# A change to a kernel

A Trainium2 kernel in Tile for eight cores. Each change is traced through the code before it is run; then its result is given, and at the end why.

## The inputs

From the reference program:

~~~python
kernel_name = 'mk_conv_seq_d1_conv_nhwc128_r2_d59a15'
~~~

The reference program's inputs, by name, type and shape, before any split over the cores:

~~~text
x: bfloat16 [32, 32, 32, 64]
L0_conv_ln1_g: bfloat16 [64]
L0_conv_ln1_b: bfloat16 [64]
L0_conv_qkv_w: bfloat16 [64, 192]
L0_conv_qkv_b: bfloat16 [192]
L0_conv_proj_w: bfloat16 [64, 64]
L0_conv_proj_b: bfloat16 [64]
L0_conv_rpb: bfloat16 [225, 4]
L0_conv_ln2_g: bfloat16 [64]
L0_conv_ln2_b: bfloat16 [64]
L0_conv_fc1_w: bfloat16 [64, 256]
L0_conv_fc1_b: bfloat16 [256]
L0_conv_fc2_w: bfloat16 [256, 64]
L0_conv_fc2_b: bfloat16 [64]
~~~

## The kernel

This version passes the check below.

~~~python
import functools
import ml_dtypes
import numpy as np
from concourse import bass, mybir
from concourse.libnrt import (
    PhysicalAddress,
    get_dma_mask_from_physical,
    logical_to_physical_core_id,
)
BF = mybir.dt.bfloat16
F32 = mybir.dt.float32
I32 = mybir.dt.int32
AF = mybir.ActivationFunctionType
ALU = mybir.AluOpType
AX = mybir.AxisListType
ENG = mybir.EngineType
ORDER = """
bn0a DVE; bn0b DVE; c0 DVE; pw0 ACT; wg POOL; W S 1 1; pq PE 0; xn0 DVE; bn1b DVE; qb ACT; pt PE 1; tr0 PE 2;
bn1a DVE; tab ACT; pc PE 3; wqk ACT; pv_ PE 0; tabm POOL; c1 DVE; pw1 ACT; xt0 DVE; W S 1 3; k0 PE 1;
xn1 DVE; bv ACT; q0 PE 2; wv ACT; v0 PE 0; ke0 ACT; ve0 ACT; bn2b DVE; W S 1 1; tr1 PE 3; bn2a DVE; xt1 DVE;
m00 ACT; c2 DVE; W S 1 1; pb PE 1; q1 PE 0; bfin ACT; m01 DVE; k1 PE 3; pw2 ACT; xn2 DVE; v1 PE 1; qe1 ACT;
ke1 ACT; s01 PE 0; bn3b DVE; m11 POOL; ve1 ACT; m10 DVE; tr2 PE 2; xt2 DVE; e01 ACT; s00 PE 1; xb0 POOL;
k2 PE 0; bn3a DVE; c3 DVE; q2 PE 3; s10 PE 0; e00 ACT; ke2 DVE; pw3 POOL; v2 PE 1; qe2 DVE; e10 ACT;
pv0 PE 2 0; m20 DVE; m21 DVE; rz0 DVE; s11 PE 1; xn3 POOL; ve2 ACT; s21 PE 0; on0 DVE; e11 ACT; tr3 PE 3;
xb1 POOL; xt3 DVE; ot0 PE 1; pv1 PE 0 2; e21 ACT; w1g POOL; k3 PE 3; oc0 ACT; s20 PE 1; rz1 DVE; on1 DVE;
ke3 ACT; xb2 POOL; q3 PE 1; p1 PE 3; e20 ACT; qe3 DVE; xb3 POOL; ot1 PE 0; rs0 PE 2; m31 DVE; w1c ACT;
pv2 PE 1 3; m30 POOL; oc1 ACT; b20b DVE; rs1 PE 0; b20a DVE; d0 DVE; px0 POOL; s30 PE 0; rz2 DVE; b21a DVE;
s31 PE 1; b21b DVE; d1 DVE; e30 ACT; on2 DVE; xh0 DVE; e31 ACT; v3 PE 1; ot2 PE 3; tt0 PE 2; TBL ACT;
px1 POOL; oc2 DVE; ht0 DVE; rs2 PE 3; xh1 DVE; f101 PE 0; f100 PE 1; b22a DVE; ve3 ACT; tt1 PE 2; b22b DVE;
pv3 PE 0 1; g010 ACT; d2 DVE; ht1 DVE; px2 POOL; g011 ACT; rz3 DVE; rf00 PE 2; g000 ACT; f110 PE 0; fl DVE;
f2000 PE; g001 ACT; f2010 PE; on3 DVE; f111 PE 1; g10 ACT; fi00 DVE; xh2 DVE; flp PE 0; rf1 PE 1; ot3 PE 2;
g11 ACT; flc DVE; oc3 DVE; f210 PE; tt2 PE 3; ht2 ACT; f211 PE; rs3 PE 0; IF IF; fi1 DVE; b23a DVE;
f120 PE 0; b23b DVE; g20 ACT; f121 PE 1; d3 DVE; rf01 PE 2; n30 DVE; n31 DVE; f2001 PE; f2011 PE; g21 ACT;
n32 DVE; n33 DVE; n34 DVE; n35 DVE; rf2 PE 3; n36 DVE; f220 PE; fi01 DVE; xh3 DVE; f221 PE; tt3 PE 2;
fi2 DVE; ht3 DVE; rf30 PE 3; f130 PE 0; g300 ACT; f131 PE 1; rf31 PE 2; g310 ACT; f2300 PE; f2310 PE;
g301 ACT; f2301 PE; fi30 DVE; g311 ACT; f2311 PE; fi31 DVE
""".replace("\n", " ").split(";")
EPS = 1e-5
NEG = -1.0e9
def input_shard_spec():
    return {"x": (("core_a", "core_b", "hbm"), None, None, None)}
def _consts():
    ident = np.eye(128, dtype=np.float32)
    fwd = np.zeros((128, 128), np.float32)
    for cp in range(2):
        for s in range(2):
            for v in range(4):
                for r in range(8):
                    h = (8 * v + r + 4) % 32
                    fwd[(cp * 2 + s) * 32 + h, ((v * 2 + s) * 2 + cp) * 8 + r] = 1.0
    pa = np.zeros((128, 128), np.float32)
    pb = np.zeros((128, 128), np.float32)
    for u in range(2):
        for c in range(8):
            for r in range(8):
                row = u * 64 + c * 8 + r
                col = ((c % 4) * 2 + c // 4) * 2 + u
                pa[row, col * 8 + r] = 1.0
                hi = 0 if r >= 4 else 1
                pb[row, (hi * 16 + col) * 4 + r % 4] = 1.0
    dup = np.zeros((128, 128), np.float32)
    for j in range(2):
        for k in range(64):
            dup[64 * j + k, k] = dup[64 * j + k, 64 + k] = 1.0
    cen = np.zeros((128, 128), np.float32)
    for u in range(2):
        cen[64 * u:64 * u + 64, 64 * u:64 * u + 64] = np.eye(64) - 1.0 / 64
    sel = np.zeros((128, 8, 8, 8), np.float32)
    for rq in range(8):
        for c in range(8):
            for r in range(8):
                sel[(7 - c) * 15 + rq + 7 - r, rq, c, r] = 1.0
    qm = np.zeros((128, 2), np.float32)
    s = (np.arange(128) // 16) % 2
    qm[:, 0] = s == 0
    qm[:, 1] = s == 1
    mk = np.zeros((2, 8, 8, 2, 2, 8, 8), np.float32)
    i = np.arange(8) >= 4
    dif = i[:, None] != i[None, :]
    for cm in range(2):
        for rm in range(2):
            cd = dif[None, :, None, :, None] & bool(cm)
            rd = dif[None, None, :, None, :] & bool(rm)
            mk[:, :, :, cm, rm] = np.where(cd | rd, NEG, 0.0)
    return [("cen", cen), ("fwd", fwd), ("qm", qm), ("dup", dup), ("mk", mk.reshape(128, 256)),
            ("sel", sel.reshape(128, 512)), ("pa", pa), ("pb", pb), ("ident", ident)]
def kernel(tc, ins, outs):
    nc = tc.nc
    PE, DVE, ACT, POOL, SP = nc.tensor, nc.vector, nc.scalar, nc.gpsimd, nc.sync
    x = ins["x"]
    out = outs[0]
    def dram(name):
        return ins["L0_conv_" + name]
    def vec(name, pattern):
        a = dram(name)
        a = a[:, :] if len(a.shape) == 2 else a[:]
        return bass.AP(a.tensor, a.offset, pattern)
    def before(first, second):
        tc.add_manual_dep(second.ins, first.ins.name,
                          mybir.DependencyInfo(mybir.DependencyClass.NoSync, mybir.DependencyReason.DATA),
                          reason="engine order")
    with (
        tc.sbuf_pool(name="cst", bufs=1) as cst,
        tc.psum_pool(name="ps", bufs=1) as psS,
        tc.psum_pool(name="pa", bufs=1) as psA,
    ):
        parts = _consts()
        blob = np.concatenate([p for _, p in parts], axis=1).astype(ml_dtypes.bfloat16)
        cdram = nc.inline_tensor(blob, name="cdram")
        groups = [("cen", "fwd", "qm"), ("dup", "mk", "sel"), ("pa", "pb", "ident")]
        C, cdma, o = {}, [], 0
        for g in groups:
            n = sum(p.shape[1] for nm, p in parts if nm in g)
            t = cst.tile([128, n], BF, name="k_" + g[0])
            cdma.append((t, o, n))
            k = 0
            for nm, p in parts:
                if nm in g:
                    C[nm] = t[:, k:k + p.shape[1]]
                    k += p.shape[1]
            o += n
        def load_const(eng, i):
            t, o_, n_ = cdma[i]
            eng.dma_start(out=t[:], in_=cdram[:, o_:o_ + n_])
        zz = cst.tile([128, 512], BF, name="zz")
        DVE.memset(zz[:], 0.0)
        ACT.preload_act_table_set("natural_log_exp_and_others")
        xs = [cst.tile([128, 2, 4, 64], BF, name=f"xs{n}") for n in range(4)]
        xp = [cst.tile([128, 2, 4, 64], BF, name=f"xp{n}") for n in range(4)]
        qkvw = cst.tile([128, 192], BF, name="qkvw")
        colb = cst.tile([128, 4], BF, name="colb")
        rows = cst.tile([1, 512], BF, name="rows")
        T0 = cst.tile([120, 32], BF, name="T0")
        wpb = cst.tile([128, 2, 64], BF, name="wpb")
        w1 = cst.tile([128, 256], BF, name="w1")
        w2 = cst.tile([128, 2, 64], BF, name="w2")
        b2c = cst.tile([128, 64], BF, name="b2c")
        ones = cst.tile([1, 128], BF, name="ones")
        DVE.memset(ones[:], 1.0)
        eps64 = cst.tile([128, 1], F32, name="eps64")
        DVE.memset(eps64[:], 64 * EPS)
        oneb = cst.tile([128, 1], BF, name="oneb")
        DVE.memset(oneb[:], 1.0)
        mhalf = cst.tile([128, 1], F32, name="mhalf")
        DVE.memset(mhalf[:], -0.5)
        wqk = cst.tile([128, 2, 2, 2, 32], BF, name="wqk")
        DVE.memset(wqk[:], 0.0)
        wv = cst.tile([128, 2, 64], BF, name="wv")
        DVE.memset(wv[:], 0.0)
        POOL.memset(wpb[:], 0.0)
        vt = [cst.tile([128, 4, 2, 4, 17], BF, name=f"vt{n}") for n in range(4)]
        def load_xs(eng, n, cp, s):
            w0 = (8 * n + 4 + 4 * cp) % 32
            eng.dma_start(out=xs[n][64 * cp + 32 * s:64 * cp + 32 * s + 32].rearrange("p u c k -> p u (c k)"),
                          in_=x[2 * s:2 * s + 2, :, w0:w0 + 4, :].rearrange("u h w c -> h u (w c)"))
        def load_xp(eng, n, cp):
            w0 = (8 * n + 4 + 4 * cp) % 32
            eng.dma_start(out=xp[n][64 * cp:64 * cp + 64].rearrange("p s c k -> p s (c k)"),
                          in_=x[:, :, w0:w0 + 4, :].rearrange("(s u) h w c -> (u h) s (w c)", s=2))
        for cp in range(2):
            for s in range(2):
                load_xs(SP, 0, cp, s)
        POOL.dma_start(out=colb[:, 0:1], in_=vec("ln1_g", [[0, 2], [1, 64], [1, 1]]))
        POOL.dma_start(out=colb[:, 1:2], in_=vec("ln1_b", [[0, 2], [1, 64], [1, 1]]))
        POOL.dma_start(out=rows[0:1, 0:192], in_=vec("qkv_b", [[192, 1], [1, 192]]))
        POOL.dma_start(out=T0[:], in_=vec("rpb", [[4, 8], [60, 15], [1, 32]]))
        SP.dma_start(out=qkvw[:], in_=vec("qkv_w", [[0, 2], [192, 64], [1, 192]]))
        load_const(SP, 0)
        load_const(SP, 1)
        for n in (1, 2):
            for cp in range(2):
                for s in range(2):
                    load_xs(SP, n, cp, s)
        load_const(SP, 2)
        for s in range(2):
            SP.dma_start(out=wpb[64 * s:64 * s + 64, s, :], in_=dram("proj_w")[:, :])
        SP.dma_start(out=rows[0:1, 192:256], in_=vec("proj_b", [[64, 1], [1, 64]]))
        for cp in range(2):
            for s in range(2):
                load_xs(SP, 3, cp, s)
        for cp in range(2):
            load_xp(SP, 0, cp)
        SP.dma_start(out=w1[:], in_=vec("fc1_w", [[0, 2], [256, 64], [1, 256]]))
        SP.dma_start(out=colb[:, 2:3], in_=vec("ln2_g", [[0, 2], [1, 64], [1, 1]]))
        SP.dma_start(out=colb[:, 3:4], in_=vec("ln2_b", [[0, 2], [1, 64], [1, 1]]))
        SP.dma_start(out=rows[0:1, 256:512], in_=vec("fc1_b", [[256, 1], [1, 256]]))
        for n in (1, 2):
            for cp in range(2):
                load_xp(SP, n, cp)
        SP.dma_start(out=w2[:], in_=dram("fc2_w")[:, :].rearrange("(t f) c -> f t c", t=2))
        SP.dma_start(out=b2c[:], in_=vec("fc2_b", [[0, 128], [1, 64]]))
        for cp in range(2):
            load_xp(SP, 3, cp)
        for n in range(4):
            POOL.memset(vt[n][:, :, :, :, 16:17], 1.0)
        def warm(n):
            pw = psS.tile([128, 2, 512], F32, name="pw", tag="S0")
            for _ in range(n):
                PE.matmul(pw[:, 0], lhsT=zz[:, 0:128], rhs=zz[:], start=True, stop=True)
        R = {}
        def tA(slot, shape, dt, nm):
            return psA.tile(shape, dt, name=nm, tag=f"A{slot}")
        def tS(slot, shape, dt, nm):
            return psS.tile(shape, dt, name=nm, tag=f"S{slot}")
        names = [step.split() for step in ORDER]
        pos = {w[0]: i for i, w in enumerate(names) if w[0] != "W"}
        reader = {"rs": "xh", "tt": "ht", "ot": "oc", "rf": "fi"}
        busy = {"A": set(), "S": set()}
        live = set()
        after = [w[0] for w in names[pos["IF"]:]]
        for w in names[:pos["IF"]]:
            key, last = w[0], None
            if key[:2] in reader and key[2:].isdigit():
                last = reader[key[:2]] + key[2:]
            elif key[:2] == "f1":
                last = "g" + key[2:]
            if last and any(k.startswith(last) for k in after):
                busy["S" if key[:2] == "f1" else "A"].add(int(w[2]))
                live.add(key)
        freeA = min(set(range(4)) - busy["A"])
        freeS = min(set(range(2)) - busy["S"])
        replaying = [False]
        def own(key, kind, sl, shape, dt, nm):
            if replaying[0] and key in live:
                return R[key]
            sl = (freeS if kind == "S" else freeA) if replaying[0] else sl[0]
            R[key] = (tS if kind == "S" else tA)(sl, shape, dt, nm)
            return R[key]
        colf = cst.tile([128, 4], F32, name="colf")
        qm = cst.tile([128, 2], F32, name="qm")
        qb = cst.tile([128, 1], F32, name="qb")
        qm4 = cst.tile([128, 2], F32, name="qm4")
        qbm = cst.tile([128, 2], F32, name="qbm")
        DIRECT = (0,)
        nt = [cst.tile([128, 8], F32, name=f"nt{i}") for i in range(2)]
        tab = cst.tile([128, 2, 2, 2, 64], BF, name="tab")
        wg = cst.tile([128, 192], BF, name="wg")
        bfin = cst.tile([128, 64], BF, name="bfin")
        w1g = cst.tile([128, 256], BF, name="w1g")
        w1c = cst.tile([128, 256], BF, name="w1c")
        b1c = cst.tile([128, 2], F32, name="b1c")
        bv = cst.tile([64, 1], BF, name="bv")
        rzall = cst.tile([128, 4, 2, 16], F32, name="rzall")
        def per_unit(shape, nm, dt=BF):
            return [cst.tile(shape, dt, name=f"{nm}{n}") for n in range(4)]
        XTs = per_unit([128, 16, 4, 8], "XT")
        OTs = per_unit([128, 16, 32], "OT")
        xns = per_unit([128, 4, 2, 64], "xn")
        Qts = per_unit([128, 2, 512], "Qt")
        Qfs = per_unit([128, 512], "Qf")
        Kts = per_unit([128, 512], "Kt")
        PTs = per_unit([128, 2, 2, 4, 2, 64], "PT")
        Ons = per_unit([128, 4, 2, 4, 16], "On")
        xb = per_unit([128, 2, 4, 64], "xb")
        xhs = per_unit([128, 4, 2, 64], "xh")
        HTs = per_unit([128, 4, 128], "HT")
        Gs = per_unit([128, 2, 2, 4, 128], "G")
        fins = per_unit([128, 2, 4, 64], "fin")
        sts = [per_unit([128, 4, 6], f"st{k}", F32) for k in range(2)]
        small = [[per_unit([128, 8], f"sm{k}{i}", F32) for i in range(3)] for k in range(2)]
        def s_wg(e, sl):
            POOL.tensor_copy(out=colf[:, 0:1], in_=colb[:, 0:1])
            POOL.tensor_tensor(out=wg[:], in0=qkvw[:], in1=colf[:, 0:1].broadcast_to([128, 192]), op=ALU.mult)
            POOL.tensor_copy(out=qm[:], in_=C["qm"])
            POOL.tensor_scalar(out=qm4[:], in0=qm[:], scalar1=0.25, scalar2=None, op0=ALU.mult)
        def s_pc(e, sl):
            R["pc"] = tA(sl[0], [128, 512], F32, "pc")
            PE.matmul(R["pc"][:, 0:192], lhsT=C["cen"], rhs=wg[:], start=True, stop=True)
        def s_wqk(e, sl):
            for u in range(2):
                us = slice(64 * u, 64 * u + 64)
                ACT.mul(wqk[us, :, :, u, :], R["pc"][us, 0:128].rearrange("p (k j c) -> p k j c", k=2, j=2), 8.0)
        def s_wv(e, sl):
            for u in range(2):
                us = slice(64 * u, 64 * u + 64)
                ACT.mul(wv[us, u, :], R["pc"][us, 128:192], 8.0)
        def s_pq(e, sl):
            pq = R["pq"] = tA(sl[0], [128, 512], F32, "pq")
            for j in range(2):
                for u in range(2):
                    o_ = slice(64 * j + 32 * u, 64 * j + 32 * u + 32)
                    PE.matmul(pq[o_, 0:1], lhsT=qkvw[0:64, 32 * j:32 * j + 32], rhs=colb[0:64, 1:2],
                              start=True, stop=False)
                    PE.matmul(pq[o_, 0:1], lhsT=rows[0:1, 32 * j:32 * j + 32], rhs=ones[0:1, 0:1],
                              start=False, stop=True)
        def s_qb(e, sl):
            ACT.mul(qb[:], R["pq"][:, 0:1], 0.25)
            for h2 in range(2):
                ACT.mul(qbm[:, h2:h2 + 1], R["pq"][:, 0:1], qm4[:, h2:h2 + 1])
        def s_pt(e, sl):
            pt = R["pt"] = tA(sl[0], [128, 8, 32], F32, "pt")
            for rq in range(8):
                for u in range(2):
                    PE.matmul(pt[64 * u:64 * u + 64, rq, :], lhsT=C["sel"][0:120, 64 * rq:64 * rq + 64],
                              rhs=T0[:], start=True, stop=True)
        def s_tab(e, sl):
            for j in range(2):
                ACT.copy(tab[64 * j:64 * j + 64, 0, 0].rearrange("p h (c r) -> p h c r", c=8),
                         R["pt"][64 * j:64 * j + 64].rearrange("p r (c h) -> p h c r", h=4)[:, 2 * j:2 * j + 2])
        def s_tabm(e, sl):
            for cm, rm in ((0, 1), (1, 0), (1, 1)):
                POOL.tensor_tensor(
                    out=tab[:, cm, rm], in0=tab[:, 0, 0],
                    in1=C["mk"][:, (cm * 2 + rm) * 64:(cm * 2 + rm + 1) * 64].unsqueeze(1).broadcast_to([128, 2, 64]),
                    op=ALU.add,
                )
        def s_pv_(e, sl):
            p = R["pv_"] = tA(sl[0], [128, 512], F32, "pv_")
            PE.matmul(p[0:64, 0:1], lhsT=qkvw[0:64, 128:192], rhs=colb[0:64, 1:2], start=True, stop=False)
            PE.matmul(p[0:64, 0:1], lhsT=rows[0:1, 128:192], rhs=ones[0:1, 0:1], start=False, stop=True)
        def s_bv(e, sl):
            ACT.copy(bv[:], R["pv_"][0:64, 0:1])
        def s_pb(e, sl):
            p = R["pb"] = tA(sl[0], [128, 512], F32, "pb")
            PE.matmul(p[:, 0:64], lhsT=bv[:].broadcast_to([64, 128]), rhs=wpb[0:64, 0, :], start=True, stop=False)
            PE.matmul(p[:, 0:64], lhsT=ones[:], rhs=rows[0:1, 192:256], start=False, stop=True)
        def s_bfin(e, sl):
            ACT.copy(bfin[:], R["pb"][:, 0:64])
        def s_w1g(e, sl):
            POOL.tensor_copy(out=colf[:, 2:3], in_=colb[:, 2:3])
            POOL.tensor_tensor(out=w1g[:], in0=w1[:], in1=colf[:, 2:3].broadcast_to([128, 256]), op=ALU.mult)
        def s_p1(e, sl):
            p1 = R["p1"] = tA(sl[0], [128, 512], F32, "p1")
            PE.matmul(p1[:, 0:256], lhsT=C["cen"], rhs=w1g[:], start=True, stop=True)
            for t in range(2):
                PE.matmul(p1[:, 256 + t:257 + t], lhsT=w1[0:64, 128 * t:128 * t + 128], rhs=colb[0:64, 3:4],
                          start=True, stop=False)
                PE.matmul(p1[:, 256 + t:257 + t], lhsT=rows[0:1, 256 + 128 * t:384 + 128 * t], rhs=ones[0:1, 0:1],
                          start=False, stop=True)
        def s_w1c(e, sl):
            ACT.mul(w1c[:], R["p1"][:, 0:256], 8.0)
            ACT.copy(b1c[:], R["p1"][:, 256:258])
        def m2(st):
            return st[:].rearrange("p c (g t) -> p c g t", t=3)[:, :, :, 2]
        def rstd(e, st, sm):
            vv, lg, rs = sm
            if e == "ACT":
                ACT.activation(lg[:].rearrange("p (c g) -> p c g", g=2), m2(st), AF.Ln, bias=eps64[:])
                ACT.activation(rs[:], lg[:], AF.Exp, scale=-0.5)
            else:
                POOL.tensor_tensor(out=rs[:], in0=vv[:], in1=mhalf[:].broadcast_to([128, 8]), op=ALU.pow)
        def addeps(st, sm):
            DVE.tensor_scalar(out=sm[0][:].rearrange("p (c g) -> p c g", g=2), in0=m2(st), scalar1=64 * EPS,
                              scalar2=None, op0=ALU.add)
        def sm_of(k, n):
            return [small[k][i][n] for i in range(3)]
        def copy(e, out_, in_):
            if e == "DVE":
                DVE.tensor_copy(out=out_.bitcast(I32), in_=in_.bitcast(I32))
            else:
                ACT.copy(out_, in_)
        def u_bn(n, half, e, sl):
            for c in range(2 * half, 2 * half + 2):
                DVE.bn_stats(out=sts[0][n][:, c, :], in_=xs[n][:, :, c, :].rearrange("p u k -> p k u"))
        def u_xn(n, e, sl):
            eng = POOL if e == "POOL" else DVE
            eng.tensor_tensor(out=xns[n][:].rearrange("p c u k -> p u c k"), in0=xs[n][:],
                              in1=small[0][2][n][:].rearrange("p (c u) -> p u c", u=2).unsqueeze(3)
                              .broadcast_to([128, 2, 4, 64]), op=ALU.mult)
        def u_tr(n, e, sl):
            p = R["tr", n] = tA(sl[0], [128, 4, 128], BF, "ptr")
            for c in range(4):
                PE.transpose(p[:, c, :], xns[n][:, c].rearrange("p a k -> p (a k)"), C["fwd"])
        def u_xt(n, e, sl):
            copy(e, XTs[n][:], R["tr", n][:].rearrange("q c (w r) -> q w c r", r=8))
        def qkmm(n, k, e, sl):
            p = R["qk"[k], n] = tA(sl[0], [128, 512], F32, "pqk")
            PE.matmul(p[:], lhsT=wqk[:, k].rearrange("p a b c -> p (a b c)"),
                      rhs=XTs[n][:].rearrange("q w c r -> q (w c r)"), start=True, stop=True)
        def u_qe(n, e, sl):
            if e == "ACT":
                ACT.activation(Qfs[n][:], R["q", n][:], AF.Identity, bias=qb[:], scale=0.25)
            else:
                DVE.tensor_scalar(out=Qfs[n][:], in0=R["q", n][:], scalar1=0.25, scalar2=qb[:], op0=ALU.mult,
                                  op1=ALU.add)
        def u_m(n, h2, e, sl):
            if n in DIRECT:
                if e == "ACT":
                    ACT.activation(Qts[n][:, h2, :], R["q", n][:], AF.Identity, bias=qbm[:, h2:h2 + 1],
                                   scale=qm4[:, h2:h2 + 1])
                else:
                    DVE.tensor_scalar(out=Qts[n][:, h2, :], in0=R["q", n][:], scalar1=qm4[:, h2:h2 + 1],
                                      scalar2=qbm[:, h2:h2 + 1], op0=ALU.mult, op1=ALU.add)
            elif e == "DVE":
                DVE.tensor_scalar(out=Qts[n][:, h2, :], in0=Qfs[n][:], scalar1=qm[:, h2:h2 + 1], scalar2=None,
                                  op0=ALU.mult)
            else:
                POOL.tensor_tensor(out=Qts[n][:, h2, :], in0=Qfs[n][:], in1=qm[:, h2:h2 + 1].broadcast_to([128, 512]),
                                   op=ALU.mult)
        def u_ke(n, e, sl):
            if e == "ACT":
                ACT.copy(Kts[n][:], R["k", n][:])
            else:
                DVE.tensor_copy(out=Kts[n][:], in_=R["k", n][:])
        def u_v(n, e, sl):
            p = R["v", n] = tA(sl[0], [128, 4, 2, 64], F32, "pV")
            for v in range(4):
                PE.matmul(p[:, v].rearrange("p u k -> p (u k)"),
                          lhsT=XTs[n][:, 4 * v:4 * v + 4].rearrange("q w c r -> q (w c r)"),
                          rhs=wv[:].rearrange("p u k -> p (u k)"), start=True, stop=True)
        def u_ve(n, e, sl):
            o_ = vt[n][:, :, :, :, 0:16].rearrange("p v u h d -> p (v u) h d")
            i_ = R["v", n][:].rearrange("p v u (h d) -> p (v u) h d", h=4)
            if e == "ACT":
                ACT.copy(o_, i_)
            else:
                DVE.tensor_copy(out=o_, in_=i_)
        def u_s(n, u, e, sl):
            cm = 1 if n == 3 else 0
            S = R["s", n, u] = tS(sl[0], [128, 2, 4, 128], F32, "S")
            for rm, vs in ((0, slice(0, 3)), (1, slice(3, 4))):
                for j in range(2):
                    js = slice(64 * j, 64 * j + 64)
                    nv = 3 if rm == 0 else 1
                    PE.matmul(S[:, j, vs, :], lhsT=C["dup"][js, :],
                              rhs=tab[js, cm, rm].rearrange("p h q -> p (h q)").unsqueeze(1)
                              .broadcast_to([64, nv, 128]),
                              start=(rm == 0), stop=False)
            for v in range(4):
                for s in range(2):
                    for j in range(2):
                        r0 = 64 * j + 32 * u
                        wsl = slice((2 * v + s) * 64, (2 * v + s) * 64 + 64)
                        PE.matmul(S[64 * s:64 * s + 64, j, v, :], lhsT=Kts[n][r0:r0 + 32, wsl],
                                  rhs=Qts[n][r0:r0 + 32, :, wsl], start=False, stop=(v == 3))
        def u_e(n, u, e, sl):
            ACT.activation(PTs[n][:, u].rearrange("p j v h q -> p (j v h q)"),
                           R["s", n, u][:].rearrange("p j v k -> p (j v k)"), AF.Exp)
        def u_pv(n, e, sl):
            if replaying[0]:
                t = tS(freeS, [128, 2, 512], F32, "Oslow")
                O = R["o", n] = [t[:, s, 0:272].rearrange("p (v h d) -> p v h d", v=4, h=4) for s in range(2)]
            else:
                O = R["o", n] = [tA(sl[s], [128, 4, 4, 17], F32, f"O{s}")[:] for s in range(2)]
            for v in range(4):
                for h in range(4):
                    for u in range(2):
                        for s in range(2):
                            ss = slice(64 * s, 64 * s + 64)
                            PE.matmul(O[s][64 * u:64 * u + 64, v, h, :], lhsT=PTs[n][ss, u, h // 2, v, h % 2, :],
                                      rhs=vt[n][ss, v, u, h, :], start=True, stop=True)
        def u_rz(n, e, sl):
            for s in range(2):
                DVE.reciprocal(out=rzall[:, n, s].rearrange("p (v h) -> p v h", v=4).unsqueeze(3),
                               in_=R["o", n][s][:, :, :, 16:17])
        def u_on(n, e, sl):
            O = R["o", n]
            rz = [rzall[:, n, s].rearrange("p (v h) -> p v h", v=4).unsqueeze(3) for s in range(2)]
            for s in range(2):
                DVE.tensor_tensor(out=Ons[n][:, :, s], in0=O[s][:, :, :, 0:16],
                                  in1=rz[s].broadcast_to([128, 4, 4, 16]), op=ALU.mult)
        def u_ot(n, e, sl):
            pO = own(f"ot{n}", "A", sl, [128, 16, 32], BF, "pO")
            for v in range(4):
                src = Ons[n][:, v].rearrange("p s h d -> p (s h d)")
                if v < 3:
                    PE.transpose(pO[:, :, 8 * v + 4:8 * v + 12], src, C["pa"])
                else:
                    dst = pO[:]
                    dst = bass.AP(dst.tensor, dst.offset, [list(dst.ap[0]), [28, 2], [32, 16], [1, 4]])
                    PE.transpose(dst, src, C["pb"])
        def u_oc(n, e, sl):
            copy(e, OTs[n][:], R[f"ot{n}"][:])
        def u_xb(n, e, sl):
            POOL.tensor_tensor(out=xb[n][:].rearrange("p s c k -> p (s c) k"),
                               in0=xp[n][:].rearrange("p s c k -> p (s c) k"),
                               in1=bfin[:].unsqueeze(1).broadcast_to([128, 8, 64]), op=ALU.add)
        def half(s):
            return slice(0, 2) if s is None else slice(s, s + 1)
        def resid(n, close, sl, nm, s=None):
            m = 2 if s is None else 1
            pp = own(nm, "A", sl, [128, m, 4, 64], F32, "pp")
            PE.matmul(pp[:].rearrange("p s c k -> p (s c k)"), lhsT=C["ident"],
                      rhs=xb[n][:, half(s)].rearrange("p s c k -> p (s c k)"), start=True, stop=False)
            for c in range(4):
                PE.matmul(pp[:, :, c, :], lhsT=OTs[n][:, 4 * c:4 * c + 4].rearrange("q a h -> q (a h)"),
                          rhs=wpb[:, half(s)].rearrange("p s k -> p (s k)"), start=False, stop=close and c == 3)
        def newton(n, k, e, sl):
            va, ya, yb = (small[1][i][n] for i in range(3))
            t0, t1 = nt
            if k == 0:
                DVE.tensor_scalar(out=ya[:].bitcast(I32), in0=va[:].bitcast(I32), scalar1=-0.5,
                                  scalar2=float(0x5F375A86), op0=ALU.mult, op1=ALU.add)
            else:
                y, yn = (ya, ya) if k < 4 else (ya, yb)
                if k % 3 == 1:
                    DVE.scalar_tensor_tensor(out=t0[:], in0=va[:], scalar=-0.5, in1=y[:], op0=ALU.mult, op1=ALU.mult)
                elif k % 3 == 2:
                    DVE.tensor_tensor(out=t1[:], in0=t0[:], in1=y[:], op=ALU.mult)
                else:
                    DVE.scalar_tensor_tensor(out=yn[:], in0=t1[:], scalar=1.5, in1=y[:], op0=ALU.add, op1=ALU.mult)
        def u_b2(n, half, e, sl):
            for c in range(2 * half, 2 * half + 2):
                DVE.bn_stats(out=sts[1][n][:, c, :], in_=R[f"rs{n}"][:, :, c, :].rearrange("p s k -> p k s"))
        def u_xh(n, e, sl):
            DVE.tensor_tensor(out=xhs[n][:].rearrange("p c s k -> p s c k"), in0=R[f"rs{n}"][:],
                              in1=small[1][2][n][:].rearrange("p (c s) -> p s c", s=2).unsqueeze(3)
                              .broadcast_to([128, 2, 4, 64]), op=ALU.mult)
        def u_tt(n, e, sl):
            p = own(f"tt{n}", "A", sl, [128, 4, 128], BF, "ptr2")
            for c in range(4):
                PE.transpose(p[:, c, :], xhs[n][:, c].rearrange("p u k -> p (u k)"), C["ident"])
        def u_ht(n, e, sl):
            copy(e, HTs[n][:], R[f"tt{n}"][:])
        def u_f1(n, t, e, sl):
            pg = own(f"f1{n}{t}", "S", sl, [128, 2, 512], F32, "pg")
            for s in range(2):
                ss = slice(64 * s, 64 * s + 64)
                PE.matmul(pg[:, s], lhsT=w1c[ss, 128 * t:128 * t + 128],
                          rhs=HTs[n][ss].rearrange("p c k -> p (c k)"), start=True, stop=True)
        def u_g(n, t, e, sl, s=None):
            ACT.activation(Gs[n][:, t, half(s)].rearrange("p s c k -> p (s c k)"),
                           R[f"f1{n}{t}"][:, half(s)].rearrange("p s k -> p (s k)"), AF.Gelu_apprx_tanh,
                           bias=b1c[:, t:t + 1])
        def u_f2(n, t, e, sl, s=None):
            ks = (0, 1) if s is None else (s,)
            rf = R[f"rf{n}" if s is None else f"rf{n}{s}"]
            for c in range(4):
                for i, k in enumerate(ks):
                    PE.matmul(rf[:, i, c, :], lhsT=Gs[n][:, t, k, c, :], rhs=w2[:, t, :], start=False,
                              stop=(c == 3 and k == ks[-1] and t == 1))
        def u_fi(n, e, sl, s=None):
            m = 8 if s is None else 4
            rf = R[f"rf{n}" if s is None else f"rf{n}{s}"]
            DVE.tensor_tensor(out=fins[n][:, half(s)].rearrange("p s c k -> p (s c) k"),
                              in0=rf[:].rearrange("p s c k -> p (s c) k"),
                              in1=b2c[:].unsqueeze(1).broadcast_to([128, m, 64]), op=ALU.add)
        def s_TBL(e, sl):
            ACT.preload_act_table_set("gelu_apprx_tanh_and_others")
        fl = {nm: cst.tile(sh, dt, name="fl_" + nm) for nm, sh, dt in
              (("a", [128, 128], F32), ("b", [128, 128], BF), ("c", [128, 1], BF), ("i", [1, 1], I32))}
        def s_fl(e, sl):
            f = rzall[:].rearrange("p a b c -> p (a b c)")
            DVE.tensor_scalar(out=fl["a"][:], in0=f, scalar1=1e-20, scalar2=None, op0=ALU.is_ge)
            DVE.scalar_tensor_tensor(out=fl["b"][:], in0=f, scalar=1e20, in1=fl["a"][:], op0=ALU.is_le, op1=ALU.mult,
                                     accum_out=fl["c"][:])
        def s_flp(e, sl):
            p = R["flp"] = tA(sl[0], [1, 1], F32, "pf")
            PE.matmul(p[:], lhsT=oneb[:], rhs=fl["c"][:], start=True, stop=True)
        def s_flc(e, sl):
            DVE.tensor_copy(out=fl["i"][:], in_=R["flp"][:])
        def slow_table():
            tabT = cst.tile([128, 2, 2, 2, 128], BF, name="tabT")
            p = tA(freeA, [128, 8, 128], BF, "pT")
            for i in range(8):
                for j in range(2):
                    PE.transpose(p[64 * j:64 * j + 64, i, :], tab[:, i // 4, i // 2 % 2, i % 2, :], C["ident"])
            DVE.tensor_copy(out=tabT[:].rearrange("p a b c k -> p (a b c) k"), in_=p[:])
            return tabT
        slow = {nm: cst.tile(sh, dt, name="slow_" + nm) for nm, sh, dt in
                (("m", [128, 8], F32), ("d", [128, 8, 64], F32), ("P", [128, 8, 64], BF))}
        def slow_softmax(n, u, j, tabT):
            cm = 1 if n == 3 else 0
            r0 = 64 * j + 32 * u
            js = slice(64 * j, 64 * j + 64)
            S = tA(freeA, [128, 4, 2, 64], F32, "Sq")
            for rm, vs in ((0, slice(0, 3)), (1, slice(3, 4))):
                nv = 3 if rm == 0 else 1
                PE.matmul(S[:, vs], lhsT=C["dup"][js, :],
                          rhs=tabT[js, cm, rm, :, js].unsqueeze(1).broadcast_to([64, nv, 2, 64]),
                          start=(rm == 0), stop=False)
            for v in range(4):
                for s in range(2):
                    wsl = slice((2 * v + s) * 64, (2 * v + s) * 64 + 64)
                    for h2 in range(2):
                        PE.matmul(S[64 * s:64 * s + 64, v, h2, :], lhsT=Qts[n][r0:r0 + 32, h2, wsl],
                                  rhs=Kts[n][r0:r0 + 32, wsl], start=False, stop=(v == 3 and h2 == 1))
            Sv = S[:].rearrange("p v h k -> p (v h) k")
            DVE.tensor_reduce(out=slow["m"][:], in_=Sv, op=ALU.max, axis=AX.X)
            DVE.tensor_tensor(out=slow["d"][:], in0=Sv, in1=slow["m"][:].unsqueeze(2).broadcast_to([128, 8, 64]),
                              op=ALU.subtract)
            ACT.activation(slow["P"][:], slow["d"][:], AF.Exp)
            p = tA(freeA, [128, 8, 128], BF, "pT")
            for i in range(8):
                for s in range(2):
                    PE.transpose(p[64 * s:64 * s + 64, i, :], slow["P"][:, i, :], C["ident"])
            for s in range(2):
                ss = slice(64 * s, 64 * s + 64)
                DVE.tensor_copy(out=PTs[n][ss, u, j].rearrange("p v h q -> p (v h) q"), in_=p[ss, :, ss])
        def s_W(e, sl):
            pw = tA(sl[0], [128, 512], F32, "pw") if e == "A" else tS(sl[0], [128, 2, 512], F32, "pw")[:, 0]
            for _ in range(sl[1]):
                PE.matmul(pw[:, :] if e == "A" else pw, lhsT=zz[:, 0:128], rhs=zz[:], start=True, stop=True)
        def safe_path():
            replaying[0] = True
            tabT = slow_table()
            for n in range(4):
                for u in range(2):
                    for j in range(2):
                        slow_softmax(n, u, j, tabT)
                redo(n, ("pv", "rz", "on", "ot", "oc", "rs", "b2", "d", "px", "n3", "xh", "tt", "ht"))
            ACT.preload_act_table_set("gelu_apprx_tanh_and_others")
            for n in range(4):
                redo(n, ("f1", "g", "rf", "f2", "fi"))
            replaying[0] = False
        def finish():
            for nm, e, *sl in names[pos["IF"] + 1:]:
                F[nm](e, [int(k) for k in sl])
        def redo(n, kinds):
            for nm, e, *sl in names[:pos["IF"]]:
                if any(nm[:len(k)] == k and nm[len(k):len(k) + 1] == str(n) or nm[:2] == k == f"n{n}" for k in kinds):
                    F[nm](e, [int(k) for k in sl])
        F = {}
        for nm in ("wg", "pc", "wqk", "wv", "pq", "qb", "pt", "tab", "tabm", "pv_", "bv", "pb", "bfin", "w1g", "p1",
                   "w1c", "TBL", "W", "fl", "flp", "flc"):
            F[nm] = locals()["s_" + nm]
        part = functools.partial
        for n in range(4):
            for nm in ("xn", "tr", "xt", "qe", "ke", "v", "ve", "pv", "rz", "on", "ot", "oc", "xb", "xh", "tt", "ht", "fi"):
                F[f"{nm}{n}"] = part(locals()["u_" + nm], n)
            for nm in ("m", "s", "e", "f1", "g", "f2"):
                for k in range(2):
                    F[f"{nm}{n}{k}"] = part(locals()["u_" + nm], n, k)
            for s in range(2):
                F[f"fi{n}{s}"] = part(u_fi, n, s=s)
                F[f"rf{n}{s}"] = part(lambda n_, s_, e, sl: resid(n_, False, sl, f"rf{n_}{s_}", s_), n, s)
                for t in range(2):
                    F[f"g{n}{t}{s}"] = part(u_g, n, t, s=s)
                    F[f"f2{n}{t}{s}"] = part(u_f2, n, t, s=s)
            for k in range(2):
                F[f"bn{n}{'ab'[k]}"] = part(u_bn, n, k)
                F[f"b2{n}{'ab'[k]}"] = part(u_b2, n, k)
            F[f"q{n}"] = part(qkmm, n, 0)
            F[f"k{n}"] = part(qkmm, n, 1)
            F[f"c{n}"] = part(lambda n_, e, sl: addeps(sts[0][n_], sm_of(0, n_)), n)
            F[f"d{n}"] = part(lambda n_, e, sl: addeps(sts[1][n_], sm_of(1, n_)), n)
            F[f"pw{n}"] = part(lambda n_, e, sl: rstd(e, sts[0][n_], sm_of(0, n_)), n)
            for k in range(7):
                F[f"n{n}{k}"] = part(newton, n, k)
            F[f"px{n}"] = part(lambda n_, e, sl: rstd(e, sts[1][n_], sm_of(1, n_)), n)
            F[f"rs{n}"] = part(lambda n_, e, sl: resid(n_, True, sl, f"rs{n_}"), n)
            F[f"rf{n}"] = part(lambda n_, e, sl: resid(n_, False, sl, f"rf{n_}"), n)
        with tc.manual_schedule(engines={ENG.PE, ENG.DVE, ENG.Activation, ENG.Pool}):
            warm(9)
            for nm, e, *sl in names[:pos["IF"]]:
                F[nm](e, [int(k) for k in sl])
            rv = nc.values_load(fl["i"][0:1, 0:1], engines={ENG.PE, ENG.DVE, ENG.Activation, ENG.Pool},
                                min_val=0, max_val=16384)
            with tc.If(rv < 16384, preferred_fallthrough_block=False) as cmp:
                saved = dict(R)
                safe_path()
                finish()
                R.clear()
                R.update(saved)
            with cmp.Else():
                finish()
        pieces = [(int(w[0][2]), int(w[0][3]) if w[0][3:] else None) for w in names if w[0][:2] == "fi"]
        units = list(dict.fromkeys(n for n, _ in pieces))
        rbufs = [cst.tile([128, 8, 256 if s is not None else 512], BF, name=f"rbuf{i}")
                 for i, (_, s) in enumerate(pieces)]
        def store(src, b0, n, s):
            m = src.shape[1]
            src = src.rearrange("p r (s k) -> p r s k", k=256)
            for cp in range(2):
                w0 = (8 * n + 4 * cp + 4) % 32
                dst = out[:, :, w0:w0 + 4, :].rearrange("(r s u) h w c -> (u h) r s (w c)", u=2, s=2)
                SP.dma_start(out=dst[:, b0:b0 + m, half(s)].rearrange("p r s k -> p (r s) k") if s is None
                             else dst[:, b0:b0 + m, s],
                             in_=src[64 * cp:64 * cp + 64].rearrange("p r s k -> p (r s) k"))
        def fin(n, s=None):
            return fins[n][:, half(s)].rearrange("p s c k -> p (s c k)")
        with tc.collective(replica_groups=[list(range(8))], shared_outs=[r[:] for r in rbufs],
                           sems=len(pieces)) as cc:
            for arm in tc.SwitchCoreId([ENG.Pool, ENG.SP], n=128):
                me = int(arm) % 128
                lg = arm.logical
                rank = lg % 8
                root = logical_to_physical_core_id(lg - rank, arm.node_id_4)
                if rank == 0:
                    cc.wait_entry_barrier(synchronizes=[r[:] for r in rbufs])
                    tot = 0
                    for r in range(1, 8):
                        src = logical_to_physical_core_id(lg - rank + r, arm.node_id_4)
                        tot += bin(get_dma_mask_from_physical(src, root)).count("1")
                    store(fin(units[0]).unsqueeze(1), 0, units[0], None)
                    for i, (n, s) in enumerate(pieces):
                        if n == units[-1] and s != 1:
                            store(fin(n).unsqueeze(1), 0, n, None)
                        cc.wait_inc(cc.sems[i], tot, acquire=[rbufs[i][:]])
                        store(rbufs[i][:, 1:8, :], 1, n, s)
                        if n in units[1:-1] and s != 0:
                            store(fin(n).unsqueeze(1), 0, n, None)
                else:
                    pa = PhysicalAddress.from_phys(root, node_id=arm.node_id_4)
                    for i, (n, s) in enumerate(pieces):
                        cc.remote_dma(rbufs[i][:, rank, :], fin(n, s),
                                      remote_sem=cc.sems[i], pid=pa.pnc, routing_id=pa.rid,
                                      dma_engine_mask=get_dma_mask_from_physical(me, root))
~~~

## The check

Each version is built for the chip and then run in the instruction-level simulator with its race detector on. The run must end, and the outputs must be finite and agree with the reference within bounds. A version can fail by a data race, a semaphore race, a deadlock, NaN or inf, wrong values, a read of memory that it has not written, or a refusal by the build. The simulator fills memory that was never written with NaN and refuses most reads of bytes that still belong to an earlier tile. Tile gives a tile its slot at its first write; tiles of one tag take their slots in the order in which the code first writes them, while other ready work may be reordered; a deadlock over slots is found when the kernel is built.

## Change 1, to the kernel above

~~~diff
--- before.py
+++ after.py
@@ -15,25 +15,25 @@
 AX = mybir.AxisListType
 ENG = mybir.EngineType
 ORDER = """
-bn0a DVE; bn0b DVE; c0 DVE; pw0 ACT; wg POOL; W S 1 1; pq PE 0; xn0 DVE; bn1b DVE; qb ACT; pt PE 1; tr0 PE 2;
-bn1a DVE; tab ACT; pc PE 3; wqk ACT; pv_ PE 0; tabm POOL; c1 DVE; pw1 ACT; xt0 DVE; W S 1 3; k0 PE 1;
-xn1 DVE; bv ACT; q0 PE 2; wv ACT; v0 PE 0; ke0 ACT; ve0 ACT; bn2b DVE; W S 1 1; tr1 PE 3; bn2a DVE; xt1 DVE;
-m00 ACT; c2 DVE; W S 1 1; pb PE 1; q1 PE 0; bfin ACT; m01 DVE; k1 PE 3; pw2 ACT; xn2 DVE; v1 PE 1; qe1 ACT;
-ke1 ACT; s01 PE 0; bn3b DVE; m11 POOL; ve1 ACT; m10 DVE; tr2 PE 2; xt2 DVE; e01 ACT; s00 PE 1; xb0 POOL;
-k2 PE 0; bn3a DVE; c3 DVE; q2 PE 3; s10 PE 0; e00 ACT; ke2 DVE; pw3 POOL; v2 PE 1; qe2 DVE; e10 ACT;
-pv0 PE 2 0; m20 DVE; m21 DVE; rz0 DVE; s11 PE 1; xn3 POOL; ve2 ACT; s21 PE 0; on0 DVE; e11 ACT; tr3 PE 3;
-xb1 POOL; xt3 DVE; ot0 PE 1; pv1 PE 0 2; e21 ACT; w1g POOL; k3 PE 3; oc0 ACT; s20 PE 1; rz1 DVE; on1 DVE;
-ke3 ACT; xb2 POOL; q3 PE 1; p1 PE 3; e20 ACT; qe3 DVE; xb3 POOL; ot1 PE 0; rs0 PE 2; m31 DVE; w1c ACT;
-pv2 PE 1 3; m30 POOL; oc1 ACT; b20b DVE; rs1 PE 0; b20a DVE; d0 DVE; px0 POOL; s30 PE 0; rz2 DVE; b21a DVE;
-s31 PE 1; b21b DVE; d1 DVE; e30 ACT; on2 DVE; xh0 DVE; e31 ACT; v3 PE 1; ot2 PE 3; tt0 PE 2; TBL ACT;
-px1 POOL; oc2 DVE; ht0 DVE; rs2 PE 3; xh1 DVE; f101 PE 0; f100 PE 1; b22a DVE; ve3 ACT; tt1 PE 2; b22b DVE;
-pv3 PE 0 1; g010 ACT; d2 DVE; ht1 DVE; px2 POOL; g011 ACT; rz3 DVE; rf00 PE 2; g000 ACT; f110 PE 0; fl DVE;
-f2000 PE; g001 ACT; f2010 PE; on3 DVE; f111 PE 1; g10 ACT; fi00 DVE; xh2 DVE; flp PE 0; rf1 PE 1; ot3 PE 2;
-g11 ACT; flc DVE; oc3 DVE; f210 PE; tt2 PE 3; ht2 ACT; f211 PE; rs3 PE 0; IF IF; fi1 DVE; b23a DVE;
-f120 PE 0; b23b DVE; g20 ACT; f121 PE 1; d3 DVE; rf01 PE 2; n30 DVE; n31 DVE; f2001 PE; f2011 PE; g21 ACT;
-n32 DVE; n33 DVE; n34 DVE; n35 DVE; rf2 PE 3; n36 DVE; f220 PE; fi01 DVE; xh3 DVE; f221 PE; tt3 PE 2;
-fi2 DVE; ht3 DVE; rf30 PE 3; f130 PE 0; g300 ACT; f131 PE 1; rf31 PE 2; g310 ACT; f2300 PE; f2310 PE;
-g301 ACT; f2301 PE; fi30 DVE; g311 ACT; f2311 PE; fi31 DVE
+bn0b DVE; bn0a DVE; c0 DVE; pw0 ACT; wg POOL; xn0 DVE; W S 1 1; pv_ PE 0; bv ACT; pq PE 1; pt PE 2; bn1b DVE;
+qb ACT; tab ACT; pc PE 3; bn1a DVE; tr0 PE 0; c1 DVE; tabm POOL; wv ACT; pw1 ACT; xt0 DVE; xn1 DVE; W S 1 3;
+v0 PE 1; wqk ACT; ve0 ACT; W S 1 1; k0 PE 2; bn2a DVE; q0 PE 3; ke0 ACT; bn2b DVE; tr1 PE 0; xt1 DVE;
+m00 ACT; c2 DVE; W S 1 1; pb PE 1; bfin ACT; v1 PE 2; pw2 ACT; m01 DVE; q1 PE 0; xn2 DVE; k1 PE 1; ve1 ACT;
+ke1 ACT; s01 PE 0; bn3b DVE; tr2 PE 3; bn3a DVE; qe1 ACT; xt2 DVE; s00 PE 1; e01 ACT; m11 DVE; xb0 POOL;
+c3 DVE; v2 PE 2; e00 ACT; q2 PE 1; m10 DVE; ve2 DVE; k2 PE 0; pw3 POOL; s11 PE 0; ke2 DVE; qe2 ACT;
+pv0 PE 3 2; m21 DVE; e11 ACT; m20 DVE; s10 PE 1; xn3 POOL; rz0 DVE; on0 DVE; s20 PE 0; e10 ACT; tr3 PE 0;
+xb1 POOL; xt3 DVE; ot0 PE 1; pv1 PE 2 3; e20 ACT; xb2 POOL; q3 PE 0; rz1 DVE; oc0 ACT; qe3 ACT; s21 PE 1;
+on1 DVE; xb3 POOL; k3 PE 1; v3 PE 0; e21 ACT; ke3 DVE; ot1 PE 2; rs0 PE 3; ve3 ACT; m31 POOL; oc1 DVE;
+pv2 PE 1 2; xr0 ACT; m30 DVE; b20a DVE; s31 PE 0; w1g POOL; b20b DVE; d0 DVE; rz2 DVE; px0 ACT; rs1 PE 0;
+xc0 POOL; e31 ACT; on2 DVE; b21b DVE; s30 PE 1; xr1 ACT; xh0 DVE; ot2 PE 1; e30 ACT; oc2 DVE; xc1 POOL;
+p1 PE 2; tt0 PE 3; b21a DVE; w1c ACT; ht0 DVE; rs2 PE 1; d1 DVE; pv3 PE 2 3; TBL ACT; b22a DVE; px1 POOL;
+f101 PE 0; b22b DVE; rz3 DVE; d2 DVE; g010 ACT; f100 PE 1; on3 DVE; g000 ACT; px2 POOL; ot3 PE 2; xh1 DVE;
+xr2 ACT; oc3 DVE; f2000 PE 3; tt1 PE 0; g011 ACT; f2010 PE; rs3 PE 2; fl DVE; ht1 DVE; xc2 POOL; g001 ACT;
+flp PE 0; fi00 DVE; f110 PE 0; b23a DVE; xr3 ACT; flc DVE; g10 ACT; f111 PE 1; b23b DVE; f2001 PE 3; xh2 DVE;
+xc3 POOL; f2011 PE; d3 DVE; g11 ACT; IF IF; n30 DVE; fi01 DVE; tt2 PE 0; n31 DVE; f210 PE 1; ht2 DVE;
+f211 PE; n32 DVE; f120 PE 0; n33 DVE; n34 DVE; n35 DVE; n36 DVE; g20 ACT; f121 PE 1; fi1 DVE; xh3 DVE;
+g21 ACT; W A 0 5; tt3 PE 0; f220 PE 1; ht3 DVE; f221 PE; f130 PE 0; f131 PE 1; fi2 DVE; g30 ACT; g31 ACT;
+W A 0 4; f230 PE 0; f231 PE; fi3 DVE
 """.replace("\n", " ").split(";")
 EPS = 1e-5
 NEG = -1.0e9
@@ -214,6 +214,8 @@
                 last = reader[key[:2]] + key[2:]
             elif key[:2] == "f1":
                 last = "g" + key[2:]
+            elif key[:2] == "f2" and len(w) > 2:
+                key, last = "rf" + key[2] + key[4:], "fi" + key[2] + key[4:]
             if last and any(k.startswith(last) for k in after):
                 busy["S" if key[:2] == "f1" else "A"].add(int(w[2]))
                 live.add(key)
@@ -231,7 +233,8 @@
         qb = cst.tile([128, 1], F32, name="qb")
         qm4 = cst.tile([128, 2], F32, name="qm4")
         qbm = cst.tile([128, 2], F32, name="qbm")
-        DIRECT = (0,)
+        DIRECT = tuple(n for n in range(4) if f"qe{n}" not in pos)
+        COPY = tuple(n for n in range(4) if f"xr{n}" in pos)
         nt = [cst.tile([128, 8], F32, name=f"nt{i}") for i in range(2)]
         tab = cst.tile([128, 2, 2, 2, 64], BF, name="tab")
         wg = cst.tile([128, 192], BF, name="wg")
@@ -252,6 +255,8 @@
         PTs = per_unit([128, 2, 2, 4, 2, 64], "PT")
         Ons = per_unit([128, 4, 2, 4, 16], "On")
         xb = per_unit([128, 2, 4, 64], "xb")
+        xr = per_unit([128, 2, 4, 64], "xr")
+        xrb = per_unit([128, 2, 4, 64], "xrb")
         xhs = per_unit([128, 4, 2, 64], "xh")
         HTs = per_unit([128, 4, 128], "HT")
         Gs = per_unit([128, 2, 2, 4, 128], "G")
@@ -512,19 +517,31 @@
             ACT.activation(Gs[n][:, t, half(s)].rearrange("p s c k -> p (s c k)"),
                            R[f"f1{n}{t}"][:, half(s)].rearrange("p s k -> p (s k)"), AF.Gelu_apprx_tanh,
                            bias=b1c[:, t:t + 1])
+        def u_xr(n, e, sl):
+            copy(e, xr[n][:].rearrange("p s c k -> p (s c k)"), R[f"rs{n}"][:].rearrange("p s c k -> p (s c k)"))
+        def u_xc(n, e, sl):
+            POOL.tensor_tensor(out=xrb[n][:].rearrange("p s c k -> p (s c) k"),
+                               in0=xr[n][:].rearrange("p s c k -> p (s c) k"),
+                               in1=b2c[:].unsqueeze(1).broadcast_to([128, 8, 64]), op=ALU.add)
         def u_f2(n, t, e, sl, s=None):
             ks = (0, 1) if s is None else (s,)
-            rf = R[f"rf{n}" if s is None else f"rf{n}{s}"]
+            key = f"rf{n}" if s is None else f"rf{n}{s}"
+            first = n in COPY and t == 0
+            if first:
+                own(key, "A", sl, [128, len(ks), 4, 64], F32, "pf2")
             for c in range(4):
                 for i, k in enumerate(ks):
-                    PE.matmul(rf[:, i, c, :], lhsT=Gs[n][:, t, k, c, :], rhs=w2[:, t, :], start=False,
-                              stop=(c == 3 and k == ks[-1] and t == 1))
+                    PE.matmul(R[key][:, i, c, :], lhsT=Gs[n][:, t, k, c, :], rhs=w2[:, t, :],
+                              start=first and c == 0 and i == 0, stop=(c == 3 and k == ks[-1] and t == 1))
         def u_fi(n, e, sl, s=None):
             m = 8 if s is None else 4
             rf = R[f"rf{n}" if s is None else f"rf{n}{s}"]
+            if n in COPY:
+                add = xrb[n][:, half(s)].rearrange("p s c k -> p (s c) k")
+            else:
+                add = b2c[:].unsqueeze(1).broadcast_to([128, m, 64])
             DVE.tensor_tensor(out=fins[n][:, half(s)].rearrange("p s c k -> p (s c) k"),
-                              in0=rf[:].rearrange("p s c k -> p (s c) k"),
-                              in1=b2c[:].unsqueeze(1).broadcast_to([128, m, 64]), op=ALU.add)
+                              in0=rf[:].rearrange("p s c k -> p (s c) k"), in1=add, op=ALU.add)
         def s_TBL(e, sl):
             ACT.preload_act_table_set("gelu_apprx_tanh_and_others")
         fl = {nm: cst.tile(sh, dt, name="fl_" + nm) for nm, sh, dt in
@@ -588,25 +605,29 @@
                 for u in range(2):
                     for j in range(2):
                         slow_softmax(n, u, j, tabT)
-                redo(n, ("pv", "rz", "on", "ot", "oc", "rs", "b2", "d", "px", "n3", "xh", "tt", "ht"))
+                kinds = ("pv", "rz", "on", "ot", "oc", "rs", "xr", "xc", "b2", "d", "px", "n", "xh", "tt", "ht")
+                redo([w[0] for w in names if w[0].startswith(tuple(f"{k}{n}" for k in kinds))])
             ACT.preload_act_table_set("gelu_apprx_tanh_and_others")
             for n in range(4):
-                redo(n, ("f1", "g", "rf", "f2", "fi"))
+                for t in range(2):
+                    redo([f"f1{n}{t}", f"g{n}{t}", f"g{n}{t}0", f"g{n}{t}1"])
+                for s in ("", "0", "1"):
+                    redo([f"rf{n}{s}", f"f2{n}0{s}", f"f2{n}1{s}", f"fi{n}{s}"])
             replaying[0] = False
         def finish():
             for nm, e, *sl in names[pos["IF"] + 1:]:
                 F[nm](e, [int(k) for k in sl])
-        def redo(n, kinds):
-            for nm, e, *sl in names[:pos["IF"]]:
-                if any(nm[:len(k)] == k and nm[len(k):len(k) + 1] == str(n) or nm[:2] == k == f"n{n}" for k in kinds):
-                    F[nm](e, [int(k) for k in sl])
+        def redo(steps):
+            for nm in steps:
+                if nm in pos and pos[nm] < pos["IF"]:
+                    F[nm](names[pos[nm]][1], [int(k) for k in names[pos[nm]][2:]])
         F = {}
         for nm in ("wg", "pc", "wqk", "wv", "pq", "qb", "pt", "tab", "tabm", "pv_", "bv", "pb", "bfin", "w1g", "p1",
                    "w1c", "TBL", "W", "fl", "flp", "flc"):
             F[nm] = locals()["s_" + nm]
         part = functools.partial
         for n in range(4):
-            for nm in ("xn", "tr", "xt", "qe", "ke", "v", "ve", "pv", "rz", "on", "ot", "oc", "xb", "xh", "tt", "ht", "fi"):
+            for nm in ("xn", "tr", "xt", "qe", "ke", "v", "ve", "pv", "rz", "on", "ot", "oc", "xb", "xr", "xc", "xh", "tt", "ht", "fi"):
                 F[f"{nm}{n}"] = part(locals()["u_" + nm], n)
             for nm in ("m", "s", "e", "f1", "g", "f2"):
                 for k in range(2):
~~~

### Trace

1. The hunks, in order.
 - ORDER is rewritten. It changes engine assignments, slots A0–A3 and S0–S1, and the IF position. `rf*` steps vanish, `xr*`/`xc*` appear, f2 first halves carry an A slot, and unit 3 is one piece (`fi3`).
 - The live/busy scan gains an f2 rule.
 - `DIRECT` and `COPY` are derived from `pos`.
 - `xr` and `xrb` are added: eight SBUF tiles of 1024 B per partition.
 - `u_xr` and `u_xc` are new. `u_f2` allocates its own PSUM tile and sets `start`. `u_fi` adds `xrb`.
 - `safe_path`/`redo` take step names; F gains xr and xc.

2. A slots, opening. Each tag has one slot, so it is enough that every reader of the old tile stands before the new tile's first write.
 - A0: pv_ (bv), tr0 (xt0), tr1 (xt1), q1 (qe1), k2 (ke2), tr3 (xt3), q3 (qe3), v3 (ve3), rs1.
 - A1: pq (qb), v0 (ve0), pb (bfin), k1 (ke1), q2 (qe2), ot0 (oc0), k3 (ke3), then pv2.
 - A2: pt (tab), k0 (ke0), v1 (ve1), v2 (ve2), then pv0's second half.
 - A3: pc (wv, wqk), q0 (m00, m01), tr2 (xt2), then pv0's first half.
 Each named reader precedes the next writer in the list; for example `m01 DVE` stands before `tr2 PE 3`.

3. A slots, middle and end.
 - A2/A3: pv0 is read by rz0 and on0 before `pv1 PE 2 3`; rz1 and on1 come before `ot1 PE 2; rs0 PE 3`.
 - oc1 precedes `pv2 PE 1 2`; rz2 and on2 precede `ot2 PE 1` and `p1 PE 2`.
 - rs0 on A3 has readers xr0, b20a, b20b and xh0, all before `tt0 PE 3`. w1c and ht0 precede `pv3 PE 2 3`.
 - rz3 and on3 precede `ot3 PE 2` and `f2000 PE 3`; oc3 precedes `rs3 PE 2`. fi00 precedes `f2001 PE 3`.
 - rs1 on A0 (b21b, xr1, b21a, xh1) precedes `tt1 PE 0`; ht1 precedes flp, flc precedes tt2, ht2 precedes `W A 0 5`. That tile has no reader. tt3 follows, ht3 precedes the second W, then f230.
 - rs2 on A1 (b22a, b22b, xr2, xh2) precedes `f210 PE 1`; fi1 precedes `f220 PE 1`.
 No release points forward.

4. S slots.
 - S0: warm, s01 (e01), s11 (e11), s20 (e20), s31 (e31), f101 (g010, g011), f110 (g10), f120 (g20), f130.
 - S1: W tiles, s00 (e00), s10 (e10), s21 (e21), s30 (e30), f100 (g000, g001), f111 (g11), f121 (g21), f131.
 g011 and g001 both stand before f110 and f111 respectively. No slot cycle was found.

5. Does any step read before its producer?
 - `u_s` reads both halves of `Qts` through `Qts[n][r0:r0+32, :, wsl]`. m11 and m10 precede s11; m21 and m20 precede s20; m31 and m30 precede s31.
 - `wv ACT` precedes v0, and `wqk ACT` precedes k0 and q0.
 - wg writes qm4 before qb reads it. tab and tabm precede s01.
 - Each pv has both its e steps and its ve before it; `e30` precedes pv3.
 - rs0–rs3 follow their oc and xb steps. fl follows rz3.
 - f2000 follows g000, f2010 follows g010, f2001 follows g001, f2011 follows g011, f210/f211 follow g10/g11, f220/f221 follow g20/g21.
 - xh3 follows n36.
 These close.

6. `px0 ACT` takes the Ln/Exp branch, which reads `sts[1][0]` directly. b20a and b20b wrote it, and small[1][2][0] is written before xh0. TBL comes later, so the table in force contains both Ln and Exp. px1 and px2 on POOL read sm[0], written by d1 and d2. d3 feeds n30.

7. DIRECT: only qe0 is absent, so DIRECT is still (0,), matching m00/m01 reading `R["q", 0]`. COPY is (0,1,2,3), since xr0–xr3 are all listed; xc0–xc3 are listed too.

8. `xr` is written by `copy(e, ...)`. All four steps are on ACT, so the int32 bitcast branch is never taken with mismatched dtypes. An ACT read of fp32 PSUM into bf16 SBUF is legal. `u_xc` on POOL touches only SBUF: xr, b2c, xrb. xc0 precedes fi00, xc1 fi1, xc2 fi2, xc3 fi3. Could xr0 on ACT and b20a on DVE collide in rs0's bank? The Trainium skill's PSUM page says colliding reads also err. Tile serializes same-bank pairs of different engines within a tensor, which orders them.

9. PSUM flags in `u_f2`. For f210, c=0 and i=0 has start=True; the other seven matmuls of t=0 have start=False on disjoint 64-column blocks. The PSUM page says first_mm clears bits over the whole 2 KiB bank in the written quadrants, and later matmuls overwrite where the bit is clear. M is 128, so all quadrants are covered. Each of the eight blocks is therefore overwritten once at t=0 and accumulated at t=1. The tile is 2·4·64·4 = 2048 B, one bank; half tiles use 1024 B. No other group shares the bank. Stale bits are cleared by the first matmul, which closes this.

10. Values: the former sum residual + MLP + b2c becomes rf + xrb, with xrb = bf16(bf16(rs) + b2c). The residual is counted once, as no `rf` resid step remains. The cost is two bf16 roundings, roughly 0.4% relative each at worst. The printed bounds are unspecified; outputs leave through the bf16 `fins` anyway.

11. Live set at IF: rs3 (reader xh3 after IF) gives A2. f2001 gives key `rf01`, with reader fi01 after IF, on A3. f2000 gives rf00, whose fi00 is before IF. g10, g11, flc and xh2 are before IF. Thus freeA=0 and freeS=0; A0's last tile is flp and S0's is f110, both fully read.

12. Replay, n=0, all on A0: ot0, oc0, rs0, xr0, b20a, b20b, d0, px0, xc0, xh0, tt0, ht0. rs0's PSUM readers all precede tt0. n=1 holds likewise with xr1, b21a and xh1 before tt1. n=2 stops at xh2, since `pos[nm] < pos["IF"]` drops tt2 and ht2. n=3 writes the live rs3 again; `start=True` on the 512-column identity matmul clears it, then b23a, xr3, b23b, xc3, d3 run. The kind "n" matches only n30–n36, all after IF and dropped.

13. Replay tail: f100, g000, g001, then f101, g010, g011 use S0 in turn. f2000 takes A0, then f2010, fi00. f2001 returns `R["rf01"]` and restarts its bank; f2011 accumulates, and fi01 reads it in `finish`. n=1 redoes f110, g10, f111, g11; its f2 steps remain for `finish`. Names such as `f200` are not in `pos`, so no wrong step is picked. `R.update(saved)` restores both live tiles for the Else arm.

14. Collective: pieces are (0,0), (0,1), (1,None), (2,None), (3,None), five semaphores. `rbufs` still total 2·256+3·512 = 2048 columns by 8. For n=3 with s None, `s != 1` holds, so rank 0 stores its own unit once and the received `rbufs[4]` once through the same whole-unit form as units 1 and 2. Senders loop over the same list, so each semaphore receives all seven increments. SBUF grows by 8 KiB; a rough total near 150 KiB stays far below 208 KiB.

15. Weighing: no cycle, early read or illegal operand was found. The riskiest new access is the multi-block accumulation into `pf2`, closed by `start=first and c == 0 and i == 0` clearing the whole bank. The remaining doubts are the extra bf16 rounding and builder behaviour on the rewritten order. The forecast is a pass.

Verdict before the run: it passes the check (chance of passing: 87 in 100).

### Result

The version passed the check.

## Why change 1 passed

A near version deadlocked:

~~~text
concourse.bass_interp.DeadlockException: Deadlock detected!
Tile pg_2157 (needed by I-2158, InstMatmult from kernel.py::514) is waiting for a slot of tag 'S0' of pool 'ps' (bufs=1); all of that tag's slots are held by pg_2153.
If the tiles on a line above must be live at the same time, raise bufs= for their tag or give some of them another tag.
Core 0, ins I-2159, InstMatmult from kernel.py::514 deadlocked waiting for instruction I-2158, InstMatmult from kernel.py::514 to start in instruction I-2159
Core 0, ins I-2160, InstActivation from kernel.py::517 deadlocked waiting for instruction I-2158, InstMatmult from kernel.py::514 to complete in instruction I-2160
[cut]
~~~

From that version to this one:

~~~diff
--- before.py
+++ after.py
@@ -606,16 +606,20 @@
                     for j in range(2):
                         slow_softmax(n, u, j, tabT)
-                redo(n, ("pv", "rz", "on", "ot", "oc", "rs", "xr", "xc", "b2", "d", "px", "n3", "xh", "tt", "ht"))
+                kinds = ("pv", "rz", "on", "ot", "oc", "rs", "xr", "xc", "b2", "d", "px", "n", "xh", "tt", "ht")
+                redo([w[0] for w in names if w[0].startswith(tuple(f"{k}{n}" for k in kinds))])
             ACT.preload_act_table_set("gelu_apprx_tanh_and_others")
             for n in range(4):
-                redo(n, ("f1", "g", "rf", "f2", "fi"))
+                for t in range(2):
+                    redo([f"f1{n}{t}", f"g{n}{t}", f"g{n}{t}0", f"g{n}{t}1"])
+                for s in ("", "0", "1"):
+                    redo([f"rf{n}{s}", f"f2{n}0{s}", f"f2{n}1{s}", f"fi{n}{s}"])
             replaying[0] = False
         def finish():
             for nm, e, *sl in names[pos["IF"] + 1:]:
                 F[nm](e, [int(k) for k in sl])
-        def redo(n, kinds):
-            for nm, e, *sl in names[:pos["IF"]]:
-                if any(nm[:len(k)] == k and nm[len(k):len(k) + 1] == str(n) or nm[:2] == k == f"n{n}" for k in kinds):
-                    F[nm](e, [int(k) for k in sl])
+        def redo(steps):
+            for nm in steps:
+                if nm in pos and pos[nm] < pos["IF"]:
+                    F[nm](names[pos[nm]][1], [int(k) for k in names[pos[nm]][2:]])
         F = {}
         for nm in ("wg", "pc", "wqk", "wv", "pq", "qb", "pt", "tab", "tabm", "pv_", "bv", "pb", "bfin", "w1g", "p1",
~~~

The most fragile place is the replay arm, where `own` sends every non-live f1 tile to one slot: `sl = (freeS if kind == "S" else freeA)`. At the IF no f1 tile is live, so freeS is 0 and both f101 and f100 take S0, although ORDER gives them slots 0 and 1.

The deciding rule: a one-slot tag frees only after the old tile's last use, here its last reader. The new ORDER runs `f101`, `g010`, `f100`, `g000`, and only later `g011`. The near version's `redo` replayed that order. f100's first matmul then needs S0, held by f101 until g011, while g011 follows g000 on ACT and g000 needs f100.

The message fits: the numbers between pg_2153 and pg_2157 leave room for exactly f101's two matmuls and g010, so pg_2153 is f101's tile, pg_2157 f100's, and I-2160 is g000.

The passing version calls `redo([f"f1{n}{t}", f"g{n}{t}", f"g{n}{t}0", f"g{n}{t}1"])` for each t. That gives f100, g000, g001, then f101, g010, g011, so each tile's readers precede the next writer.

The original kernel replayed in ORDER too, but its ORDER put `g010` and `g011` before `g000`, so the cycle could not close.

On a chip. No chip run of this version is shown, and a pass in the simulator leaves that open.

The trace in hindsight. The forecast was right. Step 13 decided it: "f100, g000, g001, then f101, g010, g011 use S0 in turn" is the order that the near version lacked. The step did not say why ORDER's own sequence would fail on one slot, and step 15 ranked the `pf2` accumulation as riskier instead. In step 14, "all seven increments" rests on masks that are not printed: `tot` sums mask bits over seven senders. Step 6 covered only the main path; the replay places `px0 ACT` after `TBL`, an order the step does not trace. The pass settles the slot-cycle doubt and, for the path the check's inputs take, the extra bf16 rounding. Whether the replay arm was executed is not shown.

To carry over. When a step order is rewritten and a fallback replays the same steps with several slots folded into one, trace the replay separately: no reader of a tile may depend, by data or through its engine's order, on the next writer of the shared slot; it is enough that every reader of each tile precedes that writer in the replayed order.
